# Two layers of gated selective scan and mixture-of-experts feed-forward

A Trainium2 kernel in raw Bass, and a series of changes to it. Each change is traced through the code, then its result is given.

The kernel runs stages k = 0 to 8, and most stages overlap the expert feed-forward of block k - 1 with the selective scan of block k and the first three state pairs of block k + 1. A stage is a list of half steps, and tables such as `SCAN`, `FETCH`, `WEIGH`, `SUM` and `GATE` say at which half each engine issues each event. For a state pair q, the tensor engine replicates B and C into PSUM, scalar makes the decays and copies B and C out, Pool or vector forms `times_b`, vector runs `scan`, Pool weights the result, and vector adds it to `acc`. The buffers `state`, `decay`, `b_now` and `c_now` have two slots indexed by `q % 2`, while `ps_b`, `du` and `acc` are single. Counting semaphores order everything across the queues: `dbu_done`, `scan_done`, `weighted` and `acc_done` rise by eight per block, and `y_psum` and `cw_ready` rise by one per block.

## The inputs

The reference program's inputs, by name, type and shape:

~~~text
x: float32 [4, 256, 256]
ctx_1024: float32 [4, 256, 128]
g_xattn: float32 [2]
g_ffn: float32 [2]
L0_xattn_in_proj_w: float32 [256, 128]
L0_xattn_conv_w: float32 [256, 4]
L0_xattn_conv_b: float32 [256]
L0_xattn_x_proj_w: float32 [40, 256]
L0_xattn_dt_proj_w: float32 [256, 8]
L0_xattn_dt_proj_b: float32 [256]
L0_xattn_A_log: float32 [256, 16]
L0_xattn_D: float32 [256]
L0_ffn_gate_w: float32 [14, 256]
L0_ffn_cls_w: float32 [14, 256]
L0_ffn_extra_scale: float32 [14]
L0_ffn_extra_bias: float32 [14]
L0_ffn_wg: float32 [14, 176, 256]
L0_ffn_wu: float32 [14, 176, 256]
L0_ffn_wd: float32 [14, 256, 176]
L0_ffn_sg: float32 [352, 256]
L0_ffn_su: float32 [352, 256]
L0_ffn_sd: float32 [256, 352]
L1_xattn_in_proj_w: float32 [256, 128]
L1_xattn_conv_w: float32 [256, 1, 4]
L1_xattn_conv_b: float32 [256]
L1_xattn_x_proj_w: float32 [40, 256]
L1_xattn_dt_proj_w: float32 [256, 8]
L1_xattn_dt_proj_b: float32 [256]
L1_xattn_A_log: float32 [256, 16]
L1_xattn_D: float32 [256]
L1_ffn_router_w: float32 [16, 256]
L1_ffn_router_bias: float32 [16]
L1_ffn_Wu: float32 [16, 256, 128]
L1_ffn_Wg: float32 [16, 256, 128]
L1_ffn_Wd: float32 [16, 128, 256]
L1_ffn_Su: float32 [1, 256, 256]
L1_ffn_Sg: float32 [1, 256, 256]
L1_ffn_Sd: float32 [1, 256, 256]
~~~

## The kernel

This version passes the check below. Parts that the changes do not touch are left out, as marked.

~~~python
from contextlib import ExitStack
import concourse.bass as bass
from concourse import mybir
import numpy as np
F32 = mybir.dt.float32
BF16 = mybir.dt.bfloat16
F32R = mybir.dt.float32r
U32 = mybir.dt.uint32
ALU = mybir.AluOpType
ACT = mybir.ActivationFunctionType
AX_X = mybir.AxisListType.X
P = 128
NB = 4
UNITS = 2 * NB
L = 256
D = 256
DCTX = 128
NH = D // P
NS = 16
DR = 8
TAPS = 4
NQ = NS // 2
GRP = 32
EXPERTS = (14, 16)
INTER = (176, 128)
SHARED = (352, 256)
PIECE = 256
HIDDEN = tuple(EXPERTS[y] * INTER[y] + SHARED[y] for y in range(2))
NP = tuple(HIDDEN[y] // PIECE for y in range(2))
WIDE = NH * 2 * PIECE
BLOCKS = 4
BT = 2 * L
EPS = 1e-5
SMALL = 16 * 6
GU_BANKS = 3
CONSTS = 5
ROUTER_STEPS = 16
SP_STEPS = 4
AFTER_SOFTPLUS = 6
LAST = {"S": 13, "first": 2 * NP[0] + 1, "L0": 2 * NP[0] + 1, "L1": 2 * NP[1] + 1, "L1 last": 2 * NP[1] + 1,
        "M": 2 * NP[1] + 1}
def scans(now, ahead):
    return [(half, 0, NQ - len(now) + i) for i, half in enumerate(now)] + [
        (half, 1, i) for i, half in enumerate(ahead)]
SCAN = {"S": scans(range(NQ), []), "first": scans([0, 2, 4, 6, 8, 10, 12, 13], [17, 19, 20]),
        "L0": scans([0, 2, 5, 7, 10], [15, 17, 20]), "L1": scans([0, 2, 4, 6, 8], [12, 14, 16]),
        "L1 last": scans([0, 2, 4, 6, 8], []), "M": []}
AHEAD = 3
FETCH = {kind: [(max(half - 1, 0), ahead, q) for half, ahead, q in SCAN[kind]
                if ahead or q != AHEAD or kind in ("S", "first")] +
               [(LAST[kind], 1, AHEAD) for half, ahead, q in SCAN[kind] if (ahead, q) == (1, 0)] for kind in SCAN}
BREP = {kind: [(max(half - (kind not in ['S']), 0), ahead, q) for half, ahead, q in FETCH[kind]] for kind in SCAN}
B_BY_VECTOR = {"S": [(0, q) for q in range(NQ)], "first": [(0, 0), (0, 1), (0, 2), (0, 6), (0, 7)], "L0": [],
               "L1": [], "L1 last": [], "M": []}
WEIGH = {kind: [(half + (kind != "S"), ahead, q) for half, ahead, q in SCAN[kind]] for kind in SCAN}
LAG = {'S': 1, 'first': 3, 'L0': 3, 'L1': 3, 'L1 last': 3, 'M': 0}
SUM = {kind: [(half + LAG[kind], ahead, q) for half, ahead, q in SCAN[kind]] for kind in SCAN}
GATE = {kind: max([half for half, ahead, q in SUM[kind] if not ahead] + [0]) for kind in SCAN}
TO_TURN = {'S': 1, 'first': 2, 'L0': 2, 'L1': 2, 'L1 last': 2, 'M': 0}
TURN_Y = {kind: GATE[kind] + TO_TURN[kind] for kind in SCAN}
TURN_X = {kind: TURN_Y[kind] + 2 for kind in SCAN}
LOGITS = {kind: TURN_X[kind] + 1 for kind in SCAN}
ROUTE = {kind: LOGITS[kind] + (kind != "S") for kind in SCAN}
BEGIN = {kind: GATE[kind] - 1 if (SCAN[kind] and SCAN[kind][-1][1]) else None for kind in SCAN}
PARTS = {"S": TURN_X["S"], "first": 2 * NP[0] - 1, "L0": 2 * NP[0] - 1, "L1": 2 * NP[1] - 1,
         "L1 last": 2 * NP[1] - 1, "M": None}
PREP = {0: [("conv", 1, 1)], 1: [("conv", 2, 0)], 2: [("proj", 1, 0)], 3: [("conv", 2, 1), ("dt", 1, 0)],
        4: [("conv", 3, 0)], 5: [("proj", 2, 0)], 6: [("conv", 3, 1), ("dt", 2, 0)], 8: [("proj", 3, 0)],
        9: [("dt", 3, 0)]}
EXP_AT, LN_AT = (0, 10), (1, 2)
SOFTPLUS_OUT = {(1, 3 + 2 * (g - 1) + i): [(g, (2 * i, 2 * i + 1))] for g in (1, 2, 3) for i in (0, 1)}
SPLIT_0 = {4: [(0, 0)], 7: [(0, 1)], 11: [(0, 2)]}
SPLIT_1 = {0: [(0, 3)], 2: [(0, 4)], 4: [(0, 5)], 10: [(0, 6)], 11: [(0, 7)], 13: [(0, 8)],
           15: [(0, 9)], 17: [(0, 10)]}
PK, at = {}, 0
for _name, _n in (("conv_b", NH), ("dt_b", NH), ("D", NH), ("A_log", NH * NS), ("xp", NH * P),
                  ("w_in", D), ("w_dt", D)):
    PK[_name] = (at, at + _n)
    at += _n
PKCOLS = at
RW = (2 * EXPERTS[0], EXPERTS[1])
def pieces_before(m, y):
    return NP[0] * m if y == 0 else NP[1] * m + NB * (NP[0] - NP[1])
def segments(y, j):
    out, f = [], j * PIECE
    while f < (j + 1) * PIECE:
        e = min(f // INTER[y], EXPERTS[y])
        end = (j + 1) * PIECE if e == EXPERTS[y] else min((e + 1) * INTER[y], (j + 1) * PIECE)
        out.append((f - j * PIECE, end - j * PIECE, e))
        f = end
    return out
def wait(eng, sem, value):
    if not isinstance(value, int) or value > 0:
        eng.wait_ge(sem, value)
def build(nc, x_in, ctx_in, pack_in, convw_in, gates_in, wide_in, down_in, router_in, rows_in, const_in,
          sel_in, out):
    with ExitStack() as stack:
        def sb(name, shape, dt=F32, on=stack):
            return on.enter_context(nc.sbuf_tensor(name, shape, dt))
        def ps(name, shape):
            return stack.enter_context(nc.psum_tensor(name, shape, F32))
        def sem(name):
            return stack.enter_context(nc.semaphore(name))
        x = sb("x", [P, NB, NH, D])
        down_w = sb("down_w", [P, NP[0], 2 * D])
        ident = sb("ident", [P, P])
        iota = sb("iota", [P, NS])
        sel = sb("sel", [P, 2 * NS], BF16)
        router_w = [sb(f"router_w{y}", [P, NH, RW[y]]) for y in range(2)]
        rows = sb("rows", [P, 2 * EXPERTS[0] + EXPERTS[1]])
        gates = sb("gates", [P, 4])
        gate_f = sb("gate_f", [P, 4])
        a_neg = sb("a_neg", [P, UNITS, NH, NS])
        d_col = sb("d_col", [P, UNITS, NH])
        minus_half = sb("minus_half", [P, NH])
        ones = sb("ones", [P, 1])
        eps = sb("eps", [P, NH])
        pause = sb("pause", [P, 1])
        u = sb("u", [P, NH, UNITS, L])
        delta = sb("delta", [P, NH, UNITS, L])
        bstack = sb("bstack", [P, UNITS, L], BF16)
        du = sb("du", [P, NH, L])
        a_now = sb("a_now", [P, NH, NS])
        decay = sb("decay", [P, 2, NH * 2 * L])
        state = sb("state", [P, 2, NH * 2 * L])
        b_now = sb("b_now", [P, 2, 2, L])
        c_now = sb("c_now", [P, 2, 2, L])
        acc = sb("acc", [P, NH, L])
        stat = [sb(f"{n}_stat", [P, NH, 6]) for n in "zx"]
        mv = [sb(f"{n}_mv", [P, NH, 2]) for n in "zx"]
        rstd = [sb(f"{n}_rstd", [P, NH]) for n in "zx"]
        normed = sb("normed", [P, NH, D])
        z_silu = sb("z_silu", [P, NH, L])
        xn_next = sb("xn_next", [P, NH, L])
        xn_hi = sb("xn_hi", [P, NH, L], F32R)
        xn_lo = sb("xn_lo", [P, NH, L], F32R)
        cw = [sb(f"cw{y}", [P, NH, EXPERTS[y] + 1]) for y in range(2)]
        cw_next = sb("cw_next", [P, NH, max(EXPERTS)])
        lg = sb("lg", [P, NH, 32])
        r_a = sb("r_a", [P, NH, NS])
# ... lines 141 to 248 left out
        def pk(y, name):
            a, b = PK[name]
            return pack[y][:, a:b]
        def flat(a):
            return a.rearrange("p b l -> p (b l)")
        def of_block(a, g):
            return a[:, :, 2 * g:2 * g + 2]
        def split_at(k, half):
            at = {0: SPLIT_0, 1: SPLIT_1, NB: {2 * j + 5: [(1, j)] for j in range(NP[1])}}
            return at[k].get(half, []) if k in at else []
        def blocks_for(k):
            return 1 if isinstance(k, int) and k < 2 else BLOCKS
        def nth_split(y, j):
            return NP[0] * y + j
        block = stack.enter_context(nc.Block())
        def times_b(eng, s, q):
# ... lines 265 to 267 left out
            else:
                eng.wait_ge(b_copied, NQ * (s - 1) + q + 1)
                b = b_now[:, q % 2]
            if q == 0:
                eng.wait_ge(du_ready, s + 1)
            wait(eng, acc_done, NQ * s + q - 1)
            eng.tensor_tensor(
                state[:, q % 2].rearrange("p (h i l) -> p h i l", h=NH, i=2),
                du[:].unsqueeze(2).broadcast_to([P, NH, 2, L]),
                b.unsqueeze(1).broadcast_to([P, NH, 2, L]), ALU.mult).then_inc(dbu_done, 1)
        def b_bank(s, q):
            return ps_gu[:, 2] if isinstance(s, int) and s == 0 and q % 2 else ps_b[:]
        def stages(eng, stage):
            stage(0, "S", None, 0)
            stage(1, "first", 0, 0)
            with eng.Fori(2, NB) as k:
                stage(k, "L0", 0, 0)
            stage(NB, "L0", 0, 1)
            with eng.Fori(NB + 1, 2 * NB - 1) as k:
                stage(k, "L1", 1, 1)
            stage(2 * NB - 1, "L1 last", 1, 1)
            stage(2 * NB, "M", 1, None)
        def events(table, kind, half):
            return [(ahead, q) for at, ahead, q in table[kind] if at == half]
        @block.sync
        def _(sp):
            def of_block_pair(y):
                sp.dma_start(pack[y][:], pack_in[y]).then_inc(pack_in_s[y], 16)
                sp.dma_start(convw[y][:], convw_in[y:y + 1, :].broadcast_to([P, TAPS * D]).rearrange(
                    "p (k e) -> p k e", k=TAPS)).then_inc(convw_in_s[y], 16)
                sp.dma_start(ctx_t[:, 2 * y:2 * y + 2], ctx_in[:, 2 * y:2 * y + 2]).then_inc(ctx_in_s[y], 16)
# ... lines 299 to 308 left out
            def raw(y, j):
                sp.dma_start(wide_raw[:, j, 1], wide_in[y][j]).then_inc(raw_in[j], 16)
# ... lines 311 to 326 left out
            def down_again(j):
                sp.wait_ge(down_done, pieces_before(NB - 1, 0) + j + 1)
                sp.dma_start(down_w[:, j], down_in[1][j]).then_inc(down_in_s[j], 16)
# ... lines 330 to 371 left out
        def _(pool):
# ... lines 373 to 378 left out
            def times_c(s, q):
                pool.wait_ge(scan_done, NQ * s + q + 1)
                pool.wait_ge(c_copied, NQ * s + q + 1)
                pair = state[:, q % 2].rearrange("p (h i l) -> p h i l", h=NH, i=2)
                nc.gpsimd.tensor_tensor(pair, pair, c_now[:, q % 2].unsqueeze(1).broadcast_to([P, NH, 2, L]),
                                        ALU.mult).then_inc(weighted, 1)
            def inverse_std(i, k):
                pool.wait_ge(mv_done[i], NH * (k + 1))
                nc.gpsimd.tensor_tensor(rstd[i][:], mv[i][:, :, 1], eps[:], ALU.add).then_inc(eps_done[i], 1)
                pool.wait_ge(eps_done[i], k + 1)
                nc.gpsimd.tensor_tensor(rstd[i][:], rstd[i][:], minus_half[:], ALU.pow).then_inc(rstd_done[i], 1)
            def stage(k, kind, my, sy):
                for half in range(LAST[kind] + 1):
                    for ahead, q in events(FETCH, kind, half):
                        if (ahead, q) not in B_BY_VECTOR[kind]:
                            times_b(nc.gpsimd, k + ahead, q)
                    for ahead, q in events(WEIGH, kind, half):
                        times_c(k + ahead, q)
                    if sy is not None and half == 3:
                        inverse_std(0, k)
                    if sy is not None and half == TURN_Y[kind]:
                        inverse_std(1, k)
                    if not isinstance(k, int):
                        continue
                    if k == 0:
# ... lines 404 to 414 left out
        def _(act):
# ... lines 416 to 428 left out
            def conv_out(g, h):
                act.wait_ge(conv_psum, 2 * g + h + 1)
                if g:
                    act.wait_ge(u_ready, 2 * (g - 1) + h + 1)
                b = half_b[:, g // 2, h:h + 1]
                nc.scalar.activation(v_th[:, h], ps_gu[:, h], ACT.Tanh, bias=b, scale=0.5)
                nc.scalar.activation(v_half[:, h], ps_gu[:, h], ACT.Identity, bias=b,
                                     scale=0.5).then_inc(conv_read, 1)
            def proj_out(g):
                act.wait_ge(xdbl_psum, g + 1)
                if g:
                    act.wait_ge(dt_psum, 2 * g)
                    act.wait_ge(split_step, 4 * g)
                nc.scalar.activation(xdbl[:], ps_out[:], ACT.Identity).then_inc(xdbl_ready, 1)
                nc.scalar.activation(bstack[:, 2 * g:2 * g + 2].rearrange("p b l -> p (b l)"),
                                     ps_out[:], ACT.Identity).then_inc(xdbl_ready, 1)
            def dt_out(g):
                y = g // 2
                for h in range(NH):
                    bank = ps_out if h else ps_t
                    act.wait_ge(dt_psum, 2 * g + h + 1)
                    b = pk(y, "dt_b")[:, h:h + 1]
                    nc.scalar.activation(flat(of_block(delta, g)[:, h]), bank[:], ACT.Relu, bias=b)
                    nc.scalar.activation(sp_w[:, g, h * BT:(h + 1) * BT], bank[:], ACT.Abs,
                                         bias=b).then_inc(dt_read, 1)
            def softplus_exp(g0, g1):
                w = sp_w[:, g0:g1].rearrange("p g f -> p (g f)")
                act.wait_ge(dt_read, 2 * g1)
                nc.scalar.activation(w, w, ACT.Exp, scale=-1.0).then_inc(exp_done, 1)
            def softplus_ln(g0, g1):
                act.wait_ge(exp_done, 1 + (g0 > 0))
                act.wait_ge(const_set, CONSTS)
                nc.scalar.activation(sp_ln[:, g0:g1].rearrange("p g f -> p (g f)"),
                                     sp_w[:, g0:g1].rearrange("p g f -> p (g f)"), ACT.Ln,
                                     bias=ones[:, 0:1]).then_inc(ln_done, 1)
            for h in range(NH):
                conv_out(0, h)
            proj_out(0)
            dt_out(0)
            softplus_exp(0, 1)
            softplus_ln(0, 1)
            conv_out(1, 0)
            def decays(s, q):
                wait(act, scan_done, NQ * s + q - 1)
                if q == 0:
                    act.wait_ge(softplus_step, SP_STEPS * blocks_for(s))
                    act.wait_ge(edge_set, 1)
                    act.wait_ge(a_now_ready, s + 1)
                if not (isinstance(s, int) and s == 0):
                    copy_b(s, q)
                for h in range(NH):
                    for i in range(2):
                        o = (h * 2 + i) * L
                        ins = nc.scalar.activation(decay[:, q % 2, o + 1:o + L], delta[:, h, s, 1:L],
                                                   ACT.Exp, scale=a_now[:, h, 2 * q + i:2 * q + i + 1])
                ins.then_inc(decay_ready, 1)
            def copy_b(s, q):
                act.wait_ge(brep_psum, NQ * s + q + 1)
                wait(act, dbu_done, NQ * s + q - 1)
                nc.scalar.activation(b_now[:, q % 2].rearrange("p i l -> p (i l)"), ps_b[:],
                                     ACT.Identity).then_inc(b_copied, 1)
            def copy_c(s, q):
                act.wait_ge(crep_psum, NQ * s + q + 1)
                wait(act, weighted, NQ * s + q - 1)
                nc.scalar.activation(c_now[:, q % 2].rearrange("p i l -> p (i l)"), ps_c[:],
                                     ACT.Identity).then_inc(c_copied, 1)
            def first_sum(s):
                act.wait_ge(u_ready, 2 * blocks_for(s))
                wait(act, y_psum, s)
                for h in range(NH):
                    nc.scalar.activation(acc[:, h], u[:, h, s], ACT.Identity,
                                         scale=d_col[:, s, h:h + 1]).then_inc(acc_init, 1)
            def stage(k, kind, my, sy):
                m = k - 1
                on, son = my is not None, sy is not None
                base = pieces_before(m, my) if on else 0
                np_ = NP[my] if on else 0
                def tanh(j, t):
                    act.wait_ge(gu_psum, 2 * (base + j) + t + 1)
                    wait(act, hid_done, 2 * base + (2 * (j - 1) + t + 1 if j else 0))
                    nc.scalar.activation(th[:, t], ps_gu[:, (2 * j + t) % GU_BANKS, 0:PIECE], ACT.Tanh,
                                         scale=0.5).then_inc(tanh_done, 1)
                def turn(j):
                    act.wait_ge(hid_psum, base + j + 1)
                    wait(act, down_done, base + j)
                    nc.scalar.activation(hid_t[:].rearrange("p k t n -> p (k t n)"), ps_t[:],
                                         ACT.Identity).then_inc(hid_t_ready, 1)
                for half in range(LAST[kind] + 1):
                    j, t = half // 2, half % 2
                    if j < np_:
                        tanh(j, t)
                    for piece in range(np_):
                        if half == 2 * piece + 3:
                            turn(piece)
                    for ahead, q in events(WEIGH, kind, half):
                        copy_c(k + ahead, q)
                    for ahead, q in events(FETCH, kind, half):
                        decays(k + ahead, q)
                    for ahead, q in events(SUM, kind, half + 1):
                        if q == 0:
                            first_sum(k + ahead)
                    if son and half == 5:
                        act.wait_ge(normed_done[0], NH * (k + 1))
                        wait(act, gated_done, k)
                        nc.scalar.activation(z_silu[:], normed[:], ACT.Tanh, scale=0.5).then_inc(z_tanh, 1)
                    if son and half == TURN_X[kind]:
                        act.wait_ge(xn_psum, k + 1)
                        wait(act, logits_psum, k)
                        wait(act, xn_lo_ready, k)
                        nc.scalar.activation(flat(xn_next[:]), ps_x[:], ACT.Identity).then_inc(xn_next_ready, 1)
                    if son and half == PARTS[kind]:
                        act.wait_ge(xn_next_ready, k + 1)
                        if on:
                            act.wait_ge(gu_psum, 2 * (base + np_))
                        nc.scalar.activation(xn_hi[:], xn_next[:], ACT.Identity).then_inc(xn_hi_ready, 1)
                    if isinstance(k, int):
                        if k == 0:
                            for what, g, h in PREP.get(half, []):
                                if what == "conv":
                                    conv_out(g, h)
                                elif what == "proj":
                                    proj_out(g)
                                else:
                                    dt_out(g)
                        if (k, half) == EXP_AT:
                            softplus_exp(1, BLOCKS)
                        if (k, half) == LN_AT:
                            softplus_ln(1, BLOCKS)
                        for y, sj in split_at(k, half):
                            act.wait_ge(raw_in[sj], 16 * (y + 1))
                            nc.scalar.activation(wide_hl[:, sj, 0], wide_raw[:, sj, 1],
                                                 ACT.Identity).then_inc(wide_hi_done, 1)
                    if not son:
                        continue
                    if half == ROUTE[kind]:
                        if sy == 0:
                            act.wait_ge(logits_done, k + 1)
                            nc.scalar.activation(r_b[:, :, 0:EXPERTS[0]], lg[:, :, EXPERTS[0]:2 * EXPERTS[0]],
                                                 ACT.Tanh, scale=0.5).then_inc(router_tanh, 1)
                        act.wait_ge(router_exp_in, k + 1)
                        nc.scalar.activation(r_e[:, :, 0:EXPERTS[sy]], r_a[:, :, 0:EXPERTS[sy]],
                                             ACT.Exp).then_inc(router_exp, 1)
            stages(act, stage)
        @block.tensor
        def _(pe):
            def conv(g, h):
                y, b0 = g // 2, 2 * (g % 2)
                pe.wait_ge(taps_ready, y + 1)
                pe.wait_ge(ctx_in_s[g % 2], 16)
                if g:
                    pe.wait_ge(conv_read, 2 * (g - 1) + h + 1)
                for k in range(TAPS):
                    mm = pe.matmul(ps_gu[:, h], w_taps[y][:, k, h * P:(h + 1) * P],
                                   ctx_t[:, b0:b0 + 2, k:k + L], start=(k == 0), stop=(k == TAPS - 1))
                mm.then_inc(conv_psum, 1)
            def proj(g):
                y = g // 2
                pe.wait_ge(u_ready, 2 * g + 2)
                pe.wait_ge(pack_in_s[y], 16)
                if g:
                    pe.wait_ge(dt_read, 2 * g)
                for h in range(NH):
                    mm = pe.matmul(ps_out[:], pk(y, "xp")[:, h * P:(h + 1) * P],
                                   flat(of_block(u, g)[:, h]), start=(h == 0), stop=(h == 1))
                mm.then_inc(xdbl_psum, 1)
            def dt(g):
                pe.wait_ge(xdbl_ready, 2 * g + 2)
                for h in range(NH):
                    pe.matmul((ps_out if h else ps_t)[:], pk(g // 2, "w_dt")[0:GRP, h * P:(h + 1) * P], xdbl[0:GRP],
                              start=True, stop=True).then_inc(dt_psum, 1)
# ... lines 599 to 604 left out
            def brep(s, q):
# ... lines 606 to 608 left out
                elif q == 0 and isinstance(s, int) and s == 1:
                    pe.wait_ge(dbu_done, NQ)
                else:
                    wait(pe, b_copied, NQ * (s - 1) + q)
                for i in range(2):
                    mm = pe.matmul(b_bank(s, q)[:, i * L:(i + 1) * L],
# ... lines 615 to 617 left out
            def crep(s, q):
                pe.wait_ge(split_step, 4 * blocks_for(s))
                wait(pe, c_copied, NQ * s + q)
                for i in range(2):
                    n = NS + 2 * q + i
                    mm = pe.matmul(ps_c[:, i * L:(i + 1) * L], sel[:, n:n + 1].broadcast_to([P, P]),
                                   bstack[:, s, :], start=True, stop=True)
                mm.then_inc(crep_psum, 1)
            def turn4(bank, src, done):
                for t in range(NH):
                    for h in range(NH):
                        mm = pe.transpose(bank[:, t * D + h * P:t * D + (h + 1) * P],
                                          src[:, h, t * P:(t + 1) * P], ident[:])
                mm.then_inc(done, 1)
            def stage(k, kind, my, sy):
                m = k - 1
                on, son = my is not None, sy is not None
                base = pieces_before(m, my) if on else 0
                np_ = NP[my] if on else 0
                def gate_up(j, t):
                    if j == 0 and t == 0:
                        pe.wait_ge(xn_hi_ready, m + 1)
                        pe.wait_ge(xn_lo_ready, m + 1)
                        wait(pe, hid_done, 2 * base)
                    elif isinstance(k, int) and k == 1 and 2 * j + t == 2:
                        pe.wait_ge(dbu_done, NQ)
                    elif 2 * j + t >= GU_BANKS:
                        pe.wait_ge(hid_done, 2 * (base + j) + t + 1 - GU_BANKS)
                    toks = slice(t * P, (t + 1) * P)
                    if t == 0:
                        pe.wait_ge(wide_lo_done, nth_split(my, j) + 1)
                    prods = [(xn[:, d, toks], wide_hl[:, j, w, d * 2 * PIECE:(d + 1) * 2 * PIECE])
                             for d in range(NH) for xn, w in ((xn_hi, 0), (xn_hi, 1), (xn_lo, 0))]
                    for i, (xn, w) in enumerate(prods):
                        mm = pe.matmul(ps_gu[:, (2 * j + t) % GU_BANKS], xn, w, start=(i == 0), stop=(i == len(prods) - 1))
                    mm.then_inc(gu_psum, 1)
                def turn(j):
                    pe.wait_ge(hid_done, 2 * (base + j) + 2)
                    wait(pe, hid_t_ready, base + j)
                    for blk in range(2):
                        for t in range(NH):
                            o = (blk * 2 + t) * P
                            mm = pe.transpose(ps_t[:, o:o + P], hid[:, j % 2, t, blk * P:(blk + 1) * P], ident[:])
                    mm.then_inc(hid_psum, 1)
                def down_product(j):
                    pe.wait_ge(hid_t_ready, base + j + 1)
                    pe.wait_ge(down_in_s[j], 16 * (my + 1))
                    if j == 0:
                        wait(pe, x_added, m)
                    for t in range(NH):
                        for blk in range(2):
                            mm = pe.matmul(ps_out[:, t * D:(t + 1) * D], hid_t[:, blk, t],
                                           down_w[:, j, blk * D:(blk + 1) * D],
                                           start=(j == 0 and blk == 0 and t == 0),
                                           stop=(j == np_ - 1 and blk == 1 and t == 1), skip_group_check=True)
                    mm.then_inc(down_done, 1)
                def of_s(half):
                    for ahead, q in events(BREP, kind, half):
                        brep(k + ahead, q)
                    for ahead, q in events(SCAN, kind, half):
                        crep(k + ahead, q)
                    if half == TURN_Y[kind]:
                        pe.wait_ge(gated_done, k + 1)
                        wait(pe, logits_done, k)
                        turn4(ps_x, acc, y_psum)
                    if half == TURN_X[kind]:
                        pe.wait_ge(normed_done[1], NH * (k + 1))
                        pe.wait_ge(x_gated, k + 1)
                        turn4(ps_x, normed, xn_psum)
                    if half == LOGITS[kind]:
                        pe.wait_ge(xn_next_ready, k + 1)
                        for t in range(NH):
                            for d in range(NH):
                                mm = pe.matmul(ps_x[:, t * 32:t * 32 + RW[sy]],
                                               xn_next[:, d, t * P:(t + 1) * P], router_w[sy][:, d],
                                               start=(d == 0), stop=(d == 1))
                        mm.then_inc(logits_psum, 1)
                for half in range(LAST[kind] + 1):
                    j, t = half // 2, half % 2
                    if j < np_:
                        gate_up(j, t)
                    for piece in range(np_):
                        if half == 2 * piece + 3:
                            turn(piece)
                    if son:
                        of_s(half)
                    for piece in range(np_):
                        if half == min(2 * piece + 4, LAST[kind]):
                            down_product(piece)
                    if isinstance(k, int) and k == 0:
                        for what, g, h in PREP.get(half, []):
                            if what == "conv":
                                conv(g, h)
                            elif what == "proj":
                                proj(g)
                            else:
                                dt(g)
            stages(pe, stage)
        @block.vector
        def _(dve):
            def taps(y):
                dve.wait_ge(convw_in_s[y], 16)
                dve.wait_ge(pack_in_s[y], 16)
                nc.vector.tensor_tensor(w_taps[y][:], pk(y, "w_in").unsqueeze(1).broadcast_to([P, TAPS, D]),
                                        convw[y][:], ALU.mult).then_inc(taps_ready, 1)
            def silu_conv(g, h):
                dve.wait_ge(conv_read, 2 * g + h + 1)
                nc.vector.scalar_tensor_tensor(out=flat(of_block(u, g)[:, h]), in0=v_th[:, h],
                                               scalar=1.0, in1=v_half[:, h], op0=ALU.add,
                                               op1=ALU.mult).then_inc(u_ready, 1)
            taps(0)
            nc.vector.memset(decay[:].rearrange("p s (g l) -> p (s g) l", l=L)[:, :, 0:1], 0.0).then_inc(edge_set, 1)
            dve.wait_ge(a_exp, 2)
            nc.vector.tensor_scalar(a_neg[:], a_neg[:], -1.0, None, ALU.mult).then_inc(a_ready, 1)
            dve.wait_ge(gate_tanh, 1)
            nc.vector.tensor_scalar(gate_f[:, 0:2], gate_f[:, 0:2], 0.5, None, ALU.mult).then_inc(gate_ready, 1)
            for h in range(NH):
                silu_conv(0, h)
            split_b(nc.vector, 0)
            softplus_end(0, range(SP_STEPS))
            dve.wait_ge(const_set, CONSTS)
            dve.wait_ge(rest_in, 16)
            def hold():
                nc.vector.memset(pause[:], 0.0)
            def stats(i, k, b):
                hold()
                for t in range(NH):
                    nc.vector.bn_stats(stat[i][:, t], x[:, b, t]).then_inc(stat_done[i], 1)
                dve.wait_ge(stat_done[i], NH * (k + 1))
                hold()
                for t in range(NH):
                    nc.vector.bn_aggr(mv[i][:, t], stat[i][:, t]).then_inc(mv_done[i], 1)
            def normalise(i, k, b):
                dve.wait_ge(mv_done[i], NH * (k + 1))
                dve.wait_ge(rstd_done[i], k + 1)
                for t in range(NH):
                    nc.vector.tensor_scalar(normed[:, t], x[:, b, t], mv[i][:, t, 0:1], rstd[i][:, t:t + 1],
                                            ALU.subtract, ALU.mult).then_inc(normed_done[i], 1)
            def router(k, sy, part):
                ne = EXPERTS[sy]
                base = ROUTER_STEPS * k
                step = [0 if part == 0 else (1, 4)[sy == 0]]
                def chain(ins):
                    step[0] += 1
                    ins.then_inc(router_step, 1)
                    dve.wait_ge(router_step, base + step[0])
                def over(a):
                    return a.unsqueeze(2).broadcast_to([P, NH, ne])
                a, e, bt = r_a[:, :, 0:ne], r_e[:, :, 0:ne], r_b[:, :, 0:ne]
                if sy:
                    bt = lg[:, :, 0:ne]
                if part == 0:
# ... lines 770 to 773 left out
                    if sy == 0:
# ... lines 775 to 779 left out
                        chain(nc.vector.scalar_tensor_tensor(out=bt, in0=bt, scalar=-1.0, in1=bt,
                                                             op0=ALU.mult, op1=ALU.max))
                    chain(nc.vector.tensor_reduce(r_one[:], bt, AX_X, ALU.max))
                    nc.vector.tensor_tensor(a, bt, over(r_one[:]), ALU.subtract).then_inc(router_exp_in, 1)
                    return
# ... lines 785 to 794 left out
                for t in range(NH):
                    ins = nc.vector.max(top[:, t], r_a[:, t, 0:ne])
                chain(ins)
                hold()
# ... lines 799 to 822 left out
            def take_weights(s, sy):
                dve.wait_ge(router_step, ROUTER_STEPS * (s + 1))
                nc.vector.tensor_copy(cw[sy][:, :, 0:EXPERTS[sy]], cw_next[:, :, 0:EXPERTS[sy]]).then_inc(cw_ready, 1)
            def begin(s):
                dve.wait_ge(softplus_step, SP_STEPS * blocks_for(s))
                dve.wait_ge(u_ready, 2 * blocks_for(s))
                wait(dve, dbu_done, NQ * s)
                nc.vector.tensor_tensor(du[:], delta[:, :, s], u[:, :, s], ALU.mult).then_inc(du_ready, 1)
                dve.wait_ge(a_ready, 1)
                wait(dve, decay_ready, NQ * s)
                nc.vector.tensor_copy(a_now[:], a_neg[:, s]).then_inc(a_now_ready, 1)
            def scan(s, q):
                dve.wait_ge(dbu_done, NQ * s + q + 1)
                dve.wait_ge(decay_ready, NQ * s + q + 1)
                nc.vector.tensor_tensor_scan(state[:, q % 2], decay[:, q % 2], state[:, q % 2], 0.0,
                                             ALU.mult, ALU.add).then_inc(scan_done, 1)
            def add_up(s, q):
                pair = state[:, q % 2].rearrange("p (h i l) -> p h i l", h=NH, i=2)
                dve.wait_ge(weighted, NQ * s + q + 1)
                if q == 0:
                    dve.wait_ge(acc_init, NH * (s + 1))
                else:
                    dve.wait_ge(acc_done, NQ * s + q)
                nc.vector.tensor_tensor(acc[:], acc[:], pair[:, :, 0], ALU.add).then_inc(acc_first, 1)
                dve.wait_ge(acc_first, NQ * s + q + 1)
                nc.vector.tensor_tensor(acc[:], acc[:], pair[:, :, 1], ALU.add).then_inc(acc_done, 1)
            def stage(k, kind, my, sy):
                m = k - 1
                on, son = my is not None, sy is not None
                base = pieces_before(m, my) if on else 0
                np_ = NP[my] if on else 0
                first = isinstance(k, int) and k == 0
                if son:
                    b = k - NB * sy
                def silu_gate(j, t):
                    dve.wait_ge(tanh_done, 2 * (base + j) + t + 1)
                    nc.vector.scalar_tensor_tensor(out=th[:, t], in0=th[:, t], scalar=1.0,
                                                   in1=ps_gu[:, (2 * j + t) % GU_BANKS, 0:PIECE], op0=ALU.add,
                                                   op1=ALU.mult).then_inc(silu_done, 1)
                def hidden(j, t):
                    dve.wait_ge(silu_done, 2 * (base + j) + t + 1)
                    if j == 0:
                        dve.wait_ge(cw_ready, m + 1)
                    wait(dve, hid_psum, base + (j - 1 if j else 0))
                    for f0, f1, e in segments(my, j):
                        ins = nc.vector.scalar_tensor_tensor(
                            out=hid[:, j % 2, t, f0:f1],
                            in0=ps_gu[:, (2 * j + t) % GU_BANKS, PIECE + f0:PIECE + f1],
                            scalar=cw[my][:, t, e:e + 1], in1=th[:, t, f0:f1], op0=ALU.mult, op1=ALU.mult)
                    ins.then_inc(hid_done, 1)
                def gate():
                    dve.wait_ge(z_silu_done, k + 1)
                    dve.wait_ge(acc_done, NQ * (k + 1))
                    nc.vector.scalar_tensor_tensor(out=acc[:], in0=acc[:], scalar=gate_f[:, sy:sy + 1],
                                                   in1=z_silu[:], op0=ALU.mult, op1=ALU.mult).then_inc(gated_done, 1)
                def update_x():
                    dve.wait_ge(y_psum, k + 1)
                    nc.vector.tensor_tensor(x[:, b].rearrange("p t e -> p (t e)"), x[:, b].rearrange("p t e -> p (t e)"),
                                            ps_x[:], ALU.add).then_inc(x_gated, 1)
                    dve.wait_ge(x_gated, k + 1)
                if kind in ("S", "first"):
                    begin(k)
                for half in range(LAST[kind] + 1):
                    j, t = half // 2, half % 2
                    if j < np_:
                        silu_gate(j, t)
                    if son:
                        if half == 1:
# ... lines 891 to 894 left out
                            stats(0, k, b)
                    for ahead, q in events(SCAN, kind, half):
                        if first:
                            times_b(nc.vector, k + ahead, q)
                    if j < np_:
                        hidden(j, t)
                    if not son:
                        continue
                    for ahead, q in events(SUM, kind, half):
                        if not first:
                            add_up(k + ahead, q)
                    for ahead, q in events(SCAN, kind, half):
                        if (ahead, q) in B_BY_VECTOR[kind] and not first:
                            times_b(nc.vector, k + ahead, q)
                        scan(k + ahead, q)
                    if isinstance(k, int):
                        for g, steps in SOFTPLUS_OUT.get((k, half), []):
                            softplus_end(g, steps)
                    if first and half == 0:
                        taps(1)
                    if first and half == 0:
                        silu_conv(1, 0)
                    if first:
                        for what, g, h in PREP.get(half - 1, []):
                            if what == "conv":
# ... lines 920 to 926 left out
                    for ahead, q in events(SUM, kind, half):
                        if first:
                            add_up(k + ahead, q)
                    if half == GATE[kind]:
# ... lines 931 to 944 left out
                    if half == ROUTE[kind] + 1:
                        router(k, sy, 1)
                    if half == max(ROUTE[kind] + 1, PARTS[kind]):
                        take_weights(k, sy)
                if on:
# ... lines 950 to 955 left out
def kernel(**inp):
# ... lines 957 to 962 left out
    def halves(a):
        return a.reshape(NH, P, -1).transpose(1, 0, 2)
    def packed(y):
        g = lambda n: v[f"L{y}_xattn_{n}"]
        proj = g("x_proj_w").T
        w_dt = np.concatenate([g("dt_proj_w").T, zeros((P - DR, D), np.float32)], 0)
        parts = [halves(g("conv_b")[:, None]), halves(g("dt_proj_b")[:, None]), halves(g("D")[:, None]),
                 halves(g("A_log")), halves(np.concatenate([proj[:, :DR], zeros((D, GRP - DR), np.float32)] + [proj[:, DR:]] * 3, 1)),
                 g("in_proj_w").T, w_dt]
        return np.ascontiguousarray(np.concatenate([p.reshape(P, -1) for p in parts], 1))
    def expert_weights(gate, up, down):
        n = gate.shape[1] // PIECE
        w = np.stack([gate, up], 1).reshape(NH, P, 2, n, PIECE).transpose(3, 1, 0, 2, 4).reshape(n, P, -1)
        d = down.reshape(n, 2, P, D).transpose(0, 2, 1, 3).reshape(n, P, -1)
        return w, d
# ... lines 978 to 990 left out
    const = np.concatenate([np.eye(P, dtype=np.float32), np.tile(np.arange(NS, dtype=np.float32), (P, 1))], 1)
# ... lines 992 to 1003 left out
    aps = {n: nc.dram_tensor(n, a.shape, _mybir.dt.from_np(a.dtype), kind="ExternalInput").ap()
           for n, a in arrays.items()}
    out = nc.dram_tensor("out", (NB, P, NH, D), _mybir.dt.float32, kind="ExternalOutput").ap()
# ... lines 1007 to 1013 left out
~~~

## The check

Each version is built for the chip and then run in the instruction-level simulator with its race detector on. The run must end, and the outputs must be finite and agree with the reference within bounds. A version can fail by a data race (a PSUM bank conflict among them), a semaphore race, a deadlock, NaN or inf, wrong values, a read of memory that it has not written, or a refusal by the build. The simulator fills memory that was never written with NaN and refuses most reads of bytes that still belong to an earlier tile.

## Change 1, to the kernel above

This one passes the check and is taken as given; a later change starts from it.

~~~diff
--- before.py
+++ after.py
@@ -32,6 +32,7 @@
 BT = 2 * L
 EPS = 1e-5
 SMALL = 16 * 6
+HID_LAG = 3
 GU_BANKS = 3
 CONSTS = 5
 ROUTER_STEPS = 16
@@ -43,20 +44,20 @@
     return [(half, 0, NQ - len(now) + i) for i, half in enumerate(now)] + [
         (half, 1, i) for i, half in enumerate(ahead)]
 SCAN = {"S": scans(range(NQ), []), "first": scans([0, 2, 4, 6, 8, 10, 12, 13], [17, 19, 20]),
-        "L0": scans([0, 2, 5, 7, 10], [15, 17, 20]), "L1": scans([0, 2, 4, 6, 8], [12, 14, 16]),
+        "L0": scans([0, 3, 6, 9, 12], [15, 18, 21]), "L1": scans([0, 2, 4, 6, 8], [12, 14, 16]),
         "L1 last": scans([0, 2, 4, 6, 8], []), "M": []}
 AHEAD = 3
 FETCH = {kind: [(max(half - 1, 0), ahead, q) for half, ahead, q in SCAN[kind]
                 if ahead or q != AHEAD or kind in ("S", "first")] +
                [(LAST[kind], 1, AHEAD) for half, ahead, q in SCAN[kind] if (ahead, q) == (1, 0)] for kind in SCAN}
-BREP = {kind: [(max(half - (kind not in ['S']), 0), ahead, q) for half, ahead, q in FETCH[kind]] for kind in SCAN}
+BREP = {kind: [(max(half - (kind not in ['S', 'L1', 'L1 last', 'first']), 0), ahead, q) for half, ahead, q in FETCH[kind]] for kind in SCAN}
 B_BY_VECTOR = {"S": [(0, q) for q in range(NQ)], "first": [(0, 0), (0, 1), (0, 2), (0, 6), (0, 7)], "L0": [],
                "L1": [], "L1 last": [], "M": []}
 WEIGH = {kind: [(half + (kind != "S"), ahead, q) for half, ahead, q in SCAN[kind]] for kind in SCAN}
-LAG = {'S': 1, 'first': 3, 'L0': 3, 'L1': 3, 'L1 last': 3, 'M': 0}
+LAG = {'S': 1, 'first': 3, 'L0': 2, 'L1': 3, 'L1 last': 3, 'M': 0}
 SUM = {kind: [(half + LAG[kind], ahead, q) for half, ahead, q in SCAN[kind]] for kind in SCAN}
 GATE = {kind: max([half for half, ahead, q in SUM[kind] if not ahead] + [0]) for kind in SCAN}
-TO_TURN = {'S': 1, 'first': 2, 'L0': 2, 'L1': 2, 'L1 last': 2, 'M': 0}
+TO_TURN = {'S': 1, 'first': 2, 'L0': 1, 'L1': 2, 'L1 last': 2, 'M': 0}
 TURN_Y = {kind: GATE[kind] + TO_TURN[kind] for kind in SCAN}
 TURN_X = {kind: TURN_Y[kind] + 2 for kind in SCAN}
 LOGITS = {kind: TURN_X[kind] + 1 for kind in SCAN}
@@ -67,11 +68,10 @@
 PREP = {0: [("conv", 1, 1)], 1: [("conv", 2, 0)], 2: [("proj", 1, 0)], 3: [("conv", 2, 1), ("dt", 1, 0)],
         4: [("conv", 3, 0)], 5: [("proj", 2, 0)], 6: [("conv", 3, 1), ("dt", 2, 0)], 8: [("proj", 3, 0)],
         9: [("dt", 3, 0)]}
-EXP_AT, LN_AT = (0, 10), (1, 2)
-SOFTPLUS_OUT = {(1, 3 + 2 * (g - 1) + i): [(g, (2 * i, 2 * i + 1))] for g in (1, 2, 3) for i in (0, 1)}
+EXP_AT, LN_AT = (0, 10), (0, LAST['S'])
+SOFTPLUS_OUT = {(1, 0 + 2 * (g - 1) + i): [(g, (2 * i, 2 * i + 1))] for g in (1, 2, 3) for i in (0, 1)}
 SPLIT_0 = {4: [(0, 0)], 7: [(0, 1)], 11: [(0, 2)]}
-SPLIT_1 = {0: [(0, 3)], 2: [(0, 4)], 4: [(0, 5)], 10: [(0, 6)], 11: [(0, 7)], 13: [(0, 8)],
-           15: [(0, 9)], 17: [(0, 10)]}
+SPLIT_1 = {0: [(0, 3)], 2: [(0, 4)], 4: [(0, 5)], 7: [(0, 6)], 9: [(0, 7)], 11: [(0, 8)], 13: [(0, 9)], 15: [(0, 10)]}
 PK, at = {}, 0
 for _name, _n in (("conv_b", NH), ("dt_b", NH), ("D", NH), ("A_log", NH * NS), ("xp", NH * P),
                   ("w_in", D), ("w_dt", D)):
@@ -697,12 +697,12 @@
                     if j < np_:
                         gate_up(j, t)
                     for piece in range(np_):
-                        if half == 2 * piece + 3:
+                        if half == min(2 * piece + HID_LAG, LAST[kind]):
                             turn(piece)
                     if son:
                         of_s(half)
                     for piece in range(np_):
-                        if half == min(2 * piece + 4, LAST[kind]):
+                        if half == min(2 * piece + HID_LAG + 1, LAST[kind]):
                             down_product(piece)
                     if isinstance(k, int) and k == 0:
                         for what, g, h in PREP.get(half, []):
~~~

## Change 2, to the kernel above

~~~diff
--- before.py
+++ after.py
@@ -43,20 +43,20 @@
     return [(half, 0, NQ - len(now) + i) for i, half in enumerate(now)] + [
         (half, 1, i) for i, half in enumerate(ahead)]
 SCAN = {"S": scans(range(NQ), []), "first": scans([0, 2, 4, 6, 8, 10, 12, 13], [17, 19, 20]),
-        "L0": scans([0, 2, 5, 7, 10], [15, 17, 20]), "L1": scans([0, 2, 4, 6, 8], [12, 14, 16]),
+        "L0": scans([0, 3, 6, 9, 12], [15, 18, 21]), "L1": scans([0, 2, 4, 6, 8], [12, 14, 16]),
         "L1 last": scans([0, 2, 4, 6, 8], []), "M": []}
 AHEAD = 3
 FETCH = {kind: [(max(half - 1, 0), ahead, q) for half, ahead, q in SCAN[kind]
                 if ahead or q != AHEAD or kind in ("S", "first")] +
                [(LAST[kind], 1, AHEAD) for half, ahead, q in SCAN[kind] if (ahead, q) == (1, 0)] for kind in SCAN}
 BREP = {kind: [(max(half - (kind not in ['S']), 0), ahead, q) for half, ahead, q in FETCH[kind]] for kind in SCAN}
-B_BY_VECTOR = {"S": [(0, q) for q in range(NQ)], "first": [(0, 0), (0, 1), (0, 2), (0, 6), (0, 7)], "L0": [],
+B_BY_VECTOR = {"S": [(0, q) for q in range(NQ)], "first": [(0, 0), (0, 1), (0, 2), (0, 3), (0, 4), (0, 5), (0, 6), (0, 7)], "L0": [],
                "L1": [], "L1 last": [], "M": []}
 WEIGH = {kind: [(half + (kind != "S"), ahead, q) for half, ahead, q in SCAN[kind]] for kind in SCAN}
-LAG = {'S': 1, 'first': 3, 'L0': 3, 'L1': 3, 'L1 last': 3, 'M': 0}
+LAG = {'S': 1, 'first': 2, 'L0': 2, 'L1': 2, 'L1 last': 2, 'M': 0}
 SUM = {kind: [(half + LAG[kind], ahead, q) for half, ahead, q in SCAN[kind]] for kind in SCAN}
 GATE = {kind: max([half for half, ahead, q in SUM[kind] if not ahead] + [0]) for kind in SCAN}
-TO_TURN = {'S': 1, 'first': 2, 'L0': 2, 'L1': 2, 'L1 last': 2, 'M': 0}
+TO_TURN = {'S': 1, 'first': 1, 'L0': 1, 'L1': 1, 'L1 last': 1, 'M': 0}
 TURN_Y = {kind: GATE[kind] + TO_TURN[kind] for kind in SCAN}
 TURN_X = {kind: TURN_Y[kind] + 2 for kind in SCAN}
 LOGITS = {kind: TURN_X[kind] + 1 for kind in SCAN}
~~~

The change gives vector every current-block `times_b` of `first`, spreads the `L0` scans, and lowers `LAG` to 2 and `TO_TURN` to 1 for `first` and both layers. Two things are to be checked: whether each vector `times_b` finds the `acc_done` count it waits for already raised by an earlier `add_up`, and whether `first_sum` overwrites `acc` only after `turn4` has read it.

In each half of stage 1 vector issues `add_up`, then `times_b`, then `scan`. `times_b(1, q)` waits for `acc_done` at `NQ * s + q - 1`, that is 7 + q. Block 0 leaves the count at 8, which serves q = 0 and 1. `add_up(1, q)` raises it to 9 + q, so a later q needs the sum of q - 2. The products of q = 2..7 stand at halves 4, 6, 8, 10, 12 and 13, and the sums of q = 0..5 at 2, 4, 6, 8, 10 and 12. Each needed sum is issued in an earlier half. All `dbu_done` steps of block 1 come from this one queue.

`TURN_Y` is 16 for `first`, 15 for `L0` and 11 for `L1`; `first_sum(k + 1)` is queued at halves 18, 16 and 13. It waits for `y_psum` at k + 1, and `turn4(ps_x, acc, y_psum)` adds one per stage, on its last transpose. Matmuls complete in program order (the Trainium skill, "TensorE: Matmul & The Clock Gate"), so `acc` has been read. The last ahead sums, at 22, 23 and 18, lie within `LAST`.

Verdict: it passes the check.

Result: the version passed the check.

## Change 3, to the kernel above

~~~diff
--- before.py
+++ after.py
@@ -49,7 +49,7 @@
 FETCH = {kind: [(max(half - 1, 0), ahead, q) for half, ahead, q in SCAN[kind]
                 if ahead or q != AHEAD or kind in ("S", "first")] +
                [(LAST[kind], 1, AHEAD) for half, ahead, q in SCAN[kind] if (ahead, q) == (1, 0)] for kind in SCAN}
-BREP = {kind: [(max(half - (kind not in ['S']), 0), ahead, q) for half, ahead, q in FETCH[kind]] for kind in SCAN}
+BREP = {kind: [(max(half - (kind not in ['S', 'L1', 'L1 last', 'first']), 0), ahead, q) for half, ahead, q in FETCH[kind]] for kind in SCAN}
 B_BY_VECTOR = {"S": [(0, q) for q in range(NQ)], "first": [(0, 0), (0, 1), (0, 2), (0, 6), (0, 7)], "L0": [],
                "L1": [], "L1 last": [], "M": []}
 WEIGH = {kind: [(half + (kind != "S"), ahead, q) for half, ahead, q in SCAN[kind]] for kind in SCAN}
~~~

The change issues `brep` for `first`, `L1` and `L1 last` in the same half as its `FETCH` event instead of one half earlier. Two things are to be checked: whether `brep` can post `brep_psum` without needing anything the scalar queue issues after the `copy_b` that waits for it, and whether each write of `ps_b` follows the `b_copied` count of its previous contents.

`copy_b(s, q)` waits for `brep_psum`, and scalar reaches it at the `FETCH` half, behind that half's `tanh`, `turn` and `copy_c`. On the tensor queue `brep` now stands in the same half, behind `gate_up` and `turn`. What precedes it there needs only earlier scalar work. `turn` at half 2p + 3 needs `hid_t_ready` of piece p - 1, copied at 2p + 1. An earlier `crep` needs the previous `c_copied`, queued one half after the previous scan. `LOGITS`, at 21 or 16, needs the copy queued at `TURN_X`, 20 or 15, before the last fetch at 23 or 19. In `first`, `brep(2, 2)` at 19 now follows the `turn4` of half 18, which needs `gated_done`, while `first_sum(2)` merely waits behind it.

Copies of B start with block 1, so `copy_b(s, q)` is number 8(s - 1) + q + 1. `brep` waits for `b_copied` at `NQ * (s - 1) + q`, exactly the preceding copy. `brep(1, 0)` waits instead for `dbu_done` at 8, all products of block 0. From block 1 on, every refill of `ps_b` therefore follows its last reader.

Verdict: it passes the check.

Result: the version passed the check.

## Change 4, on top of change 3

~~~diff
--- before.py
+++ after.py
@@ -42,8 +42,8 @@
 def scans(now, ahead):
     return [(half, 0, NQ - len(now) + i) for i, half in enumerate(now)] + [
         (half, 1, i) for i, half in enumerate(ahead)]
-SCAN = {"S": scans(range(NQ), []), "first": scans([0, 2, 4, 6, 8, 10, 12, 13], [17, 19, 20]),
-        "L0": scans([0, 2, 5, 7, 10], [15, 17, 20]), "L1": scans([0, 2, 4, 6, 8], [12, 14, 16]),
+SCAN = {"S": scans(range(NQ), []), "first": scans([0, 2, 5, 7, 9, 11, 13, 14], [17, 19, 20]),
+        "L0": scans([0, 3, 6, 9, 12], [15, 18, 21]), "L1": scans([0, 2, 4, 6, 8], [12, 14, 16]),
         "L1 last": scans([0, 2, 4, 6, 8], []), "M": []}
 AHEAD = 3
 FETCH = {kind: [(max(half - 1, 0), ahead, q) for half, ahead, q in SCAN[kind]
@@ -53,10 +53,10 @@
 B_BY_VECTOR = {"S": [(0, q) for q in range(NQ)], "first": [(0, 0), (0, 1), (0, 2), (0, 6), (0, 7)], "L0": [],
                "L1": [], "L1 last": [], "M": []}
 WEIGH = {kind: [(half + (kind != "S"), ahead, q) for half, ahead, q in SCAN[kind]] for kind in SCAN}
-LAG = {'S': 1, 'first': 3, 'L0': 3, 'L1': 3, 'L1 last': 3, 'M': 0}
+LAG = {'S': 1, 'first': 3, 'L0': 2, 'L1': 3, 'L1 last': 3, 'M': 0}
 SUM = {kind: [(half + LAG[kind], ahead, q) for half, ahead, q in SCAN[kind]] for kind in SCAN}
 GATE = {kind: max([half for half, ahead, q in SUM[kind] if not ahead] + [0]) for kind in SCAN}
-TO_TURN = {'S': 1, 'first': 2, 'L0': 2, 'L1': 2, 'L1 last': 2, 'M': 0}
+TO_TURN = {'S': 1, 'first': 2, 'L0': 1, 'L1': 2, 'L1 last': 2, 'M': 0}
 TURN_Y = {kind: GATE[kind] + TO_TURN[kind] for kind in SCAN}
 TURN_X = {kind: TURN_Y[kind] + 2 for kind in SCAN}
 LOGITS = {kind: TURN_X[kind] + 1 for kind in SCAN}
~~~

The change moves `first` scans from the third to the eighth one half later, spreads the `L0` scans, and shortens `LAG` and `TO_TURN` for `L0`. Two things are to be checked: whether `router(k, sy, 1)` and `take_weights` fall at halves within `LAST[kind]` for every kind, and whether vector and pool `times_b` raise `dbu_done` in the order of `q` that `scan` assumes.

The second router part runs at `ROUTE[kind] + 1`: 13 of 13 for `S`, 20 of 23 for `L0`, 18 of 19 for `L1` and `L1 last`. For `first` the last current scan is at 14, so `GATE` is 17, `TURN_X` 21, `LOGITS` 22 and `ROUTE` 23. The event falls at 24, past `LAST` 23, and `take_weights` with it. Stage 2's `hidden` would wait for `cw_ready` 2 with 1 posted. That is a fault, but stage 1 breaks earlier, at half 5.

Vector forms q = 0, 1, 2, 6, 7 and Pool q = 3, 4, 5. `scan(1, 2)`, at half 5, waits for `dbu_done` 11, meant as the end of vector's `times_b(1, 2)`. Pool's `times_b(1, 3)` waits for `b_copied` 4 and `acc_done` 10. `add_up(1, 1)` posts 10 at half 2 + 3 = 5, and vector issues sums before products and scans. Of `dbu_done`, `copy_b(1, 3)` asks only 10. Pool can therefore post the eleventh count while vector's product is unfinished. The wait passes on `state` slot 0 unwritten; vector's drain gives no protection (the Trainium skill, "VectorE: DVE Perf Modes").

Verdict: it fails with a semaphore race.

Result: the version failed with a semaphore race.

~~~text
SemaphoreRace: DVE (I-5139) waits for semaphore $159 dbu_done >= 11, which can be met by DVE (I-5137) (incremented it to 11) and also by Pool (I-230) (incremented it to 12): on hardware the wait may pass after either.
~~~

## Change 5, on top of change 1

~~~diff
--- before.py
+++ after.py
@@ -43,21 +43,21 @@
 def scans(now, ahead):
     return [(half, 0, NQ - len(now) + i) for i, half in enumerate(now)] + [
         (half, 1, i) for i, half in enumerate(ahead)]
-SCAN = {"S": scans(range(NQ), []), "first": scans([0, 2, 4, 6, 8, 10, 12, 13], [17, 19, 20]),
-        "L0": scans([0, 3, 6, 9, 12], [15, 18, 21]), "L1": scans([0, 2, 4, 6, 8], [12, 14, 16]),
+SCAN = {"S": scans(range(NQ), []), "first": scans([0, 2, 4, 6, 8, 10, 12, 14], [17, 19, 21]),
+        "L0": scans([0, 3, 6, 9, 11], [15, 18, 21]), "L1": scans([0, 2, 4, 6, 8], [12, 15, 17]),
         "L1 last": scans([0, 2, 4, 6, 8], []), "M": []}
 AHEAD = 3
 FETCH = {kind: [(max(half - 1, 0), ahead, q) for half, ahead, q in SCAN[kind]
                 if ahead or q != AHEAD or kind in ("S", "first")] +
                [(LAST[kind], 1, AHEAD) for half, ahead, q in SCAN[kind] if (ahead, q) == (1, 0)] for kind in SCAN}
-BREP = {kind: [(max(half - (kind not in ['S', 'L1', 'L1 last', 'first']), 0), ahead, q) for half, ahead, q in FETCH[kind]] for kind in SCAN}
-B_BY_VECTOR = {"S": [(0, q) for q in range(NQ)], "first": [(0, 0), (0, 1), (0, 2), (0, 6), (0, 7)], "L0": [],
+BREP = {kind: [(max(half - (kind not in ['S']), 0), ahead, q) for half, ahead, q in FETCH[kind]] for kind in SCAN}
+B_BY_VECTOR = {"S": [(0, q) for q in range(NQ)], "first": [(0, 0), (0, 1), (0, 2), (0, 3), (0, 4), (0, 5), (0, 6), (0, 7)], "L0": [],
                "L1": [], "L1 last": [], "M": []}
 WEIGH = {kind: [(half + (kind != "S"), ahead, q) for half, ahead, q in SCAN[kind]] for kind in SCAN}
-LAG = {'S': 1, 'first': 3, 'L0': 2, 'L1': 3, 'L1 last': 3, 'M': 0}
+LAG = {'S': 1, 'first': 2, 'L0': 2, 'L1': 2, 'L1 last': 2, 'M': 0}
 SUM = {kind: [(half + LAG[kind], ahead, q) for half, ahead, q in SCAN[kind]] for kind in SCAN}
 GATE = {kind: max([half for half, ahead, q in SUM[kind] if not ahead] + [0]) for kind in SCAN}
-TO_TURN = {'S': 1, 'first': 2, 'L0': 1, 'L1': 2, 'L1 last': 2, 'M': 0}
+TO_TURN = {'S': 1, 'first': 2, 'L0': 2, 'L1': 2, 'L1 last': 2, 'M': 0}
 TURN_Y = {kind: GATE[kind] + TO_TURN[kind] for kind in SCAN}
 TURN_X = {kind: TURN_Y[kind] + 2 for kind in SCAN}
 LOGITS = {kind: TURN_X[kind] + 1 for kind in SCAN}
@@ -518,7 +518,7 @@
                     if j < np_:
                         tanh(j, t)
                     for piece in range(np_):
-                        if half == 2 * piece + 3:
+                        if half == min(2 * piece + HID_LAG, LAST[kind]):
                             turn(piece)
                     for ahead, q in events(WEIGH, kind, half):
                         copy_c(k + ahead, q)
@@ -697,7 +697,7 @@
                     if j < np_:
                         gate_up(j, t)
                     for piece in range(np_):
-                        if half == min(2 * piece + HID_LAG, LAST[kind]):
+                        if half == 2 * piece + 3:
                             turn(piece)
                     if son:
                         of_s(half)
~~~

The change retimes scans, sets `LAG` and `TO_TURN` to 2 outside `S` and `M`, restores the earlier `brep`, gives vector all current `times_b` of `first`, and moves `HID_LAG` to the scalar `turn`. Two things are to be checked: whether `dbu_done` rises in `q` order across both engines, and whether every `add_up`, `router` and `take_weights` event falls within `LAST[kind]`.

In stage 1 vector issues all eight `times_b(1, q)`, each directly before `scan(1, q)`, whose threshold is 9 + q. Their `acc_done` counts come from sums at halves 2 to 12, ahead of the products of q = 2..7 at 4 to 14. Pool's first increment is `times_b(2, 0)`. It waits for `du_ready` 3, which `begin(2)` posts only after its own wait for `dbu_done` 16, so no threshold up to 16 can be met by Pool. `B_BY_VECTOR` is empty for `L0`, `L1` and `L1 last`, so from there one queue counts in order of q.

With `LAG` 2 the last sums are at 23 for `first` and `L0`, 19 for `L1`, and 10 for `L1 last`; `LAST` is 23, 23, 19 and 19. `GATE` is 16, 13, 10 and 10, which puts `router(k, sy, 1)` at 23, 20, 17 and 17, and `take_weights` at 23, 21, 17 and 17. `S` keeps 13 of 13. `HID_LAG` is 3, and 2 * 10 + 3 = 23 and 2 * 8 + 3 = 19 equal `LAST`, so both `turn` conditions select the same halves.

Verdict: it passes the check.

Result: the version passed the check.

## Change 6, to the kernel above

~~~diff
--- before.py
+++ after.py
@@ -42,8 +42,8 @@
 def scans(now, ahead):
     return [(half, 0, NQ - len(now) + i) for i, half in enumerate(now)] + [
         (half, 1, i) for i, half in enumerate(ahead)]
-SCAN = {"S": scans(range(NQ), []), "first": scans([0, 2, 4, 6, 8, 10, 12, 13], [17, 19, 20]),
-        "L0": scans([0, 2, 5, 7, 10], [15, 17, 20]), "L1": scans([0, 2, 4, 6, 8], [12, 14, 16]),
+SCAN = {"S": scans(range(NQ), []), "first": scans([0, 2, 4, 6, 8, 10, 12, 14], [17, 19, 21]),
+        "L0": scans([0, 3, 6, 9, 11], [15, 18, 21]), "L1": scans([0, 2, 4, 6, 8], [12, 15, 17]),
         "L1 last": scans([0, 2, 4, 6, 8], []), "M": []}
 AHEAD = 3
 FETCH = {kind: [(max(half - 1, 0), ahead, q) for half, ahead, q in SCAN[kind]
@@ -53,7 +53,7 @@
 B_BY_VECTOR = {"S": [(0, q) for q in range(NQ)], "first": [(0, 0), (0, 1), (0, 2), (0, 6), (0, 7)], "L0": [],
                "L1": [], "L1 last": [], "M": []}
 WEIGH = {kind: [(half + (kind != "S"), ahead, q) for half, ahead, q in SCAN[kind]] for kind in SCAN}
-LAG = {'S': 1, 'first': 3, 'L0': 3, 'L1': 3, 'L1 last': 3, 'M': 0}
+LAG = {'S': 1, 'first': 2, 'L0': 2, 'L1': 2, 'L1 last': 2, 'M': 0}
 SUM = {kind: [(half + LAG[kind], ahead, q) for half, ahead, q in SCAN[kind]] for kind in SCAN}
 GATE = {kind: max([half for half, ahead, q in SUM[kind] if not ahead] + [0]) for kind in SCAN}
 TO_TURN = {'S': 1, 'first': 2, 'L0': 2, 'L1': 2, 'L1 last': 2, 'M': 0}
~~~

The change retimes the scans of `first`, `L0` and `L1` and lowers `LAG` from 3 to 2 outside `S` and `M`, leaving `B_BY_VECTOR` and `TO_TURN` alone. Two things are to be checked: whether `router(k, sy, 1)` and `take_weights` fall within `LAST[kind]` for every kind, and whether a `dbu_done` count reached in `first` always means that the `times_b` awaited by `scan` has finished.

With `LAG` 2, `GATE` is 16 for `first`, 13 for `L0` and 10 for `L1` and `L1 last`. `ROUTE` becomes 22, 19 and 16, so `router(k, sy, 1)` stands at 23, 20 and 17 and `take_weights` at 23, 21 and 17, within 23, 23 and 19. `S` keeps 13 of 13. This place holds.

In `first`, `B_BY_VECTOR` leaves q = 3, 4, 5 to Pool. `scan(1, 2)` is at half 4 and waits for `dbu_done` 11, meant as the completion of vector's `times_b(1, 2)`. Pool's `times_b(1, 3)` waits for `b_copied` 4 and for `acc_done` 8 + 3 - 1 = 10. `add_up(1, 1)` posts that 10, and its half is 2 + 2 = 4, where vector issues sums before products and scans. Of `dbu_done`, `copy_b(1, 3)` asks only 10, so nothing holds Pool behind vector's wait. With the count at 10, Pool's increment can arrive first and make it 11. `scan` then starts on `state[:, 0]` while its product is still being written; same-engine order does not cover that read (the Trainium skill, "VectorE: DVE Perf Modes").

Verdict: it fails with a semaphore race.

Result: the version failed with a semaphore race.

~~~text
SemaphoreRace: Pool (I-230) increments semaphore 159:dbu_done from 11 to 12 and is not ordered after DVE (I-5123)'s wait for it >= 11, which can be met by DVE (I-5121) (incremented it to 11) and also by this update: on hardware the wait may pass after either.
~~~
